# A change to a kernel

A Trainium2 kernel in raw Bass. Each change is traced through the code before it is run; then its result is given, and at the end why.

## The inputs

The reference program's inputs, by name, type and shape:

~~~text
x: float32 [12500, 64]
src: int32 [212500]
dst: int32 [212500]
edge_attr_32: float32 [212500, 32]
edge_type_200: int32 [212500]
L0_gnn_r: float32 [200, 64]
L0_gnn_W: float32 [64, 64]
L1_gnn_W1: float32 [64, 160]
L1_gnn_b1: float32 [64]
L1_gnn_W2: float32 [64, 64]
L1_gnn_b2: float32 [64]
L1_gnn_w_ih: float32 [192, 64]
L1_gnn_w_hh: float32 [192, 64]
L1_gnn_b_ih: float32 [192]
L1_gnn_b_hh: float32 [192]
L2_gnn_W1: float32 [64, 128]
L2_gnn_b1: float32 [128]
L2_gnn_W2: float32 [128, 64]
L2_gnn_b2: float32 [64]
L2_gnn_eps: float32 [1]
L3_gnn_W_l: float32 [64, 64]
L3_gnn_b_l: float32 [64]
L3_gnn_W_r: float32 [64, 64]
~~~

## The kernel

This version passes the check below. Parts that the changes do not touch are left out, as marked.

~~~python
from contextlib import ExitStack
import concourse.bass as bass
from concourse import mybir
ALU = mybir.AluOpType
ACT = mybir.ActivationFunctionType
AX_X = mybir.AxisListType.X
F32 = mybir.dt.float32
BF16 = mybir.dt.bfloat16
I32 = mybir.dt.int32
P = 128
N_NODES = 12500
N_EDGES = 212500
F = 64
EDGE_F = 32
HID = 128
J = 104
NP = J * P
JG = 4
GN = JG * P
# ... lines 20 to 22 left out
K = 8
ST = K * P
SUPERS = -(-N_EDGES // ST)
SUPERS += SUPERS % 2
HALF = SUPERS // 2
TILES = SUPERS * K
EP = TILES * P
PAD_NODE = N_NODES
JU = -(-(PAD_NODE + 1) // P)
# ... lines 32 to 34 left out
GT = 4
SPAN_GROUPS = GT * P
SPAN_ROWS = SHARE * SPAN_GROUPS
SPANS = -(-(-(-(EP + (SHARE - 1) * JU * P) // SPAN_ROWS)) // 4) * 4
SORTED_ROWS = SPANS * SPAN_ROWS
FILLS = 16
FILL_ROWS = SORTED_ROWS // (FILLS * P)
PACK2 = 2 * P
PACK = 2 * P
W = 80
ENDS = W + EDGE_F + 1
BASE_MAX = NP - P
EPS = 1e-5
# ... lines 48 to 53 stand in the diff
assert SPAN_GROUPS * SPANS * SHARE >= EP + (SHARE - 1) * JU * P and JU * P <= NP
assert SUPERS % RING == 0 and SPANS % RING == 0 and 0 < LAST_TILES <= K
assert GROUPS % 2 == 0 and J % CHUNKS == 0 and PAD_NODE + P <= NP <= PACK * W and HALF <= P
def need(eng, sem, value):
    if not (isinstance(value, int) and value <= 0):
        eng.wait_ge(sem, value)
def first_then_loop(eng, n):
    yield 0
    with eng.Fori(1, n) as i:
        yield i
def first_loop_last(eng, n):
    yield 0
    with eng.Fori(1, n - 1) as i:
        yield i
    yield n - 1
def tiles_of(s):
    return LAST_TILES if isinstance(s, int) and s == SUPERS - 1 else K
def gnn_kernel(nc, x_in, src_steps, src_rows, src_cols, dst_cols, edge_t, w0bd, w1ab, w1c, w2x, wihx, whx,
               w21, b21, w22, b22, eps_in, wl3, wr3b, out):
    with ExitStack() as ctx:
        def sb(c, name, shape, dt=F32):
            return c.enter_context(nc.sbuf_tensor(name, shape, dt))
        def psum(c, name, shape, dt=F32):
            return c.enter_context(nc.psum_tensor(name, shape, dt))
        def lasting_sem(name):
            return ctx.enter_context(nc.semaphore(name))
        stage_sems = []
        def sem(name):
            stage_sems.append(nc.alloc_semaphore(name=name))
            return stage_sems[-1]
# ... lines 84 to 94 left out
        lo_tab = nc.dram_tensor("lo_tab", [SUPERS + 1, ST], BF16).ap()
# ... lines 96 to 99 left out
        h_nm = sb(ctx, "h_nm", [P, J, F])
        acc_t = sb(ctx, "acc_t", [P, NP])
        dstf = sb(ctx, "dstf", [P, TILES + K])
# ... lines 103 to 105 left out
        base_all = sb(ctx, "base_all", [P, SUPERS + 1])
        meta = sb(ctx, "meta", [1, SUPERS], I32)
        meta_lag = sb(ctx, "meta_lag", [1, SUPERS], I32)
        cumx = sb(ctx, "cumx", [1, SUPERS], I32)
        ident = sb(ctx, "ident", [P, P])
        identb = sb(ctx, "identb", [P, P], BF16)
        iotab = sb(ctx, "iotab", [P, P], BF16)
        pidx = sb(ctx, "pidx", [P, 1])
# ... lines 114 to 128 left out
        def hold(eng, semaphore, value):
            if not (isinstance(value, int) and value <= 0):
                eng.wait_ge(semaphore, value)
                eng.sem_inc(passed, 1)
        sent = [lasting_sem(f"sent{r}") for r in range(RING)]
        idx = sb(ctx, "idx", [P, RING, K], I32)
# ... lines 135 to 141 left out
        class Norm:
# ... lines 143 to 159 left out
            def variance(self, dve, c):
# ... lines 161 to 164 left out
                dve.tensor_scalar(st[:, 3, cc], st[:, 2, cc], 1.0 / F, EPS, ALU.mult, ALU.add).then_inc(var_ready, 1)
            def rescale(self, dve, c):
# ... lines 167 to 170 left out
                dve.scalar_tensor_tensor(out=h_nm[:, cc, :], in0=h_nm[:, cc, :], scalar=0.0,
                                         in1=st[:, 1, cc, None].to_broadcast([P, width, F]), op0=ALU.max,
                                         op1=ALU.mult).then_inc(normed, 1)
# ... lines 174 to 184 left out
            def store(self, sp, table):
                for c, cc in enumerate(self.chunks):
                    sp.wait_ge(normed, self.chunks_before + c + 1)
                    sp.dma_start(by_node(table)[:, cc, :], h_nm[:, cc, :]).then_inc(table_stored, 16)
# ... lines 189 to 194 left out
        with ExitStack() as ph:
# ... lines 196 to 231 left out
            src_in, dst_in, x_loaded, w_loaded, biases_in = (
                sem("src_in"), sem("dst_in"), sem("x_loaded"), sem("w_loaded"), sem("biases_in"))
            iotas, zeros_ready, zeroed, idents = sem("iotas"), sem("zeros_ready"), sem("zeroed"), sem("idents")
            prep, fill_cleared, rows_in, rows_masked, lo_rows_ready, lo_stored, shares, shares_summed = (
                sem(n) for n in ("prep", "fill_cleared", "rows_in", "rows_masked", "lo_rows_ready", "lo_stored", "shares",
                                 "shares_summed"))
            ranges_ready, ranges_turned, range_cols, ranges_spread = (
                sem("ranges_ready"), sem("ranges_turned"), sem("range_cols"), sem("ranges_spread"))
            los, his, counted = sem("los"), sem("his"), sem("counted")
            zero_ready, his_coded, deg_ready, deg_rooted = (
                sem("zero_ready"), sem("his_coded"), sem("deg_ready"), sem("deg_rooted"))
            srcf_ready, dstf_ready, tails_set, pool_coded = (
                sem("srcf_ready"), sem("dstf_ready"), sem("tails_set"), sem("pool_coded"))
            b2_negated, gate_folded, gate_kept = sem("b2_negated"), sem("gate_folded"), sem("gate_kept")
            summed, mean_ready, x_centered, x_squared, x_rooted, rstd_ready, x_scaled = (
                sem("summed"), sem("mean_ready"), sem("x_centered"), sem("x_squared"), sem("x_rooted"), sem("rstd_ready"),
                sem("x_scaled"))
            dinv_ready, dinv_turned = sem("dinv_ready"), sem("dinv_turned")
            def stretch(eng, low, high):
                if low == 0:
                    yield 0
                    low = 1
                with eng.Fori(low, high) as i:
                    yield i
            with nc.Block() as block:
                @block.sync
                def _(sp):
# ... lines 259 to 268 left out
                    sp.dma_start(lo_tab[SUPERS:SUPERS + 1, :], rows_lo[0:1, 0, :]).then_inc(lo_stored, 16)
                    for c, end in enumerate(ends):
                        cc = slice(ends[c - 1] if c else 0, end)
                        sp.wait_ge(x_scaled, end)
                        sp.dma_start(by_node(u_tab)[:, cc, :], h_nm[:, cc, :]).then_inc(table_stored, 16)
# ... lines 274 to 342 left out
                def _(dve):
# ... lines 344 to 357 left out
                    def one_hots(low, high):
                        for i in stretch(dve, low, high):
                            for b in range(2):
                                u = 2 * i + b
                                tiles = bass.ds(u * UT, UT)
                                hold(dve, counted, u - 1)
                                dve.tensor_tensor(one_lo[:, b, :, :, :], iota_k[:, None, :, :].to_broadcast([P, K, P, 2]),
                                                  src_lo[:, tiles].rearrange("p (q k) -> p q k", k=2)[:, :, None, :]
                                                  .to_broadcast([P, K, P, 2]), ALU.is_equal).then_inc(los, 1)
                                dve.tensor_tensor(one_hi[:, b, :, :, :], iota_k[:, None, 0:JU, :].to_broadcast([P, K, JU, 2]),
                                                  hi_b[:, tiles].rearrange("p (q k) -> p q k", k=2)[:, :, None, :]
                                                  .to_broadcast([P, K, JU, 2]), ALU.is_equal).then_inc(his, 1)
# ... lines 370 to 510 left out
        def window_parts_of(s, eng, table=meta):
            word = eng.value_load(table[0:1, bass.ds(s, 1)], min_val=0, max_val=BASE_MAX * PACK + PACK - 1)
            return word // PACK, word % PACK
        def window_parts(i, b, eng, table=meta):
# ... lines 515 to 521 left out
        with ExitStack() as ph:
            rel = sb(ph, "rel", [P, 2, K])
# ... lines 524 to 547 left out
            win_x, rel_f, rel_ready, dst_spread, hot_ready, consts_set = (
# ... lines 549 to 798 left out
        with ExitStack() as ph:
# ... lines 800 to 803 left out
            hot = sb(ph, "hot0", [P, RING, GT, P])
# ... lines 805 to 815 left out
            ps_seg = psum(ph, "ps_seg0", [P, RING, 4, P])
            ps_iota = psum(ph, "ps_iota0", [P, 4, P])
            ps_base = psum(ph, "ps_base0", [P, 4 * P])
            landed = [sem(f"s0_landed{r}") for r in range(RING)]
            hot_ready = [sem(f"s0_hot_ready{b}") for b in range(2)]
# ... lines 821 to 829 left out
            with nc.Block() as block:
# ... lines 831 to 853 left out
                def _(dve):
                    def one_hots(r, base):
                        return dve.scalar_tensor_tensor(
                            out=hot[:, r, :, :], in0=ps_iota[:, 0:1, :].to_broadcast([P, GT, P]), scalar=base,
                            in1=kept_nodes[:, r, :, None].to_broadcast([P, GT, P]), op0=ALU.add, op1=ALU.is_equal)
# ... lines 859 to 882 left out
                    def add_pairs(i, r, s):
# ... lines 884 to 887 left out
                        if r % 2 == 0:
                            hold(dve, nodes_kept, s + 1)
                            one_hots(r, span_base[:, bass.ds(s, 1)]).then_inc(hot_ready[0], 1)
                    dve.tensor_copy(ps_iota[:, 0, :], iotab[:, :]).then_inc(iota_set, 1)
                    dve.memset(one_row[:, :], 1.0).then_inc(one_set, 1)
                    dve.memset(heads[:, SPANS:SPANS + 1], float(PAD_NODE)).then_inc(tail_set, 1)
                    dve.tensor_copy(iota_a[:, :], iotab[:, :]).then_inc(iota_set, 1)
                    dve.wait_ge(iota_set, 1)
                    dve.wait_ge(tail_set, 1)
                    dve.wait_ge(heads_in, 16)
                    dve.tensor_tensor(more_r[:, 0, :], heads[:, 1:SPANS + 1], heads[:, 0:SPANS],
                                      ALU.subtract).then_inc(meta_step, 1)
                    dve.wait_ge(meta_step, 1)
                    dve.tensor_scalar(more_r[:, 1, :], more_r[:, 0, :], 7, None, ALU.arith_shift_right).then_inc(meta_step, 1)
# ... lines 902 to 904 left out
                    dve.scalar_tensor_tensor(out=span_meta[:, :], in0=heads[:, 0:SPANS], scalar=float(PACK2),
                                             in1=head_rows[:, 0, :], op0=ALU.mult, op1=ALU.add).then_inc(meta_step, 1)
# ... lines 907 to 909 left out
                    dve.tensor_tensor(more_r[:, 0, :], head_rows[:, 1, :], head_rows[:, 0, :],
                                      ALU.subtract).then_inc(meta_step, 1)
# ... lines 912 to 925 left out
                def _(act):
                    act.wait_ge(iota_set, 2)
                    act.wait_ge(base_kept, 1)
                    for i in first_then_loop(act, SPAN_TURNS):
                        for r in range(RING):
# ... lines 931 to 933 left out
                            nc.scalar.activation(kept_nodes[:, r, :], landed_rows[:, r, :, 0, F],
                                                 ACT.Copy).then_inc(nodes_kept, 1)
# ... lines 936 to 950 left out
                            nc.scalar.activation(hot[:, r, :, :], off_sq[:, :, :], ACT.Relu, bias=1.0,
                                                 scale=-1.0).then_inc(hot_ready[1], 1)
                @block.tensor
                def _(pe):
# ... lines 955 to 959 left out
                    def further_products(b, s):
# ... lines 961 to 967 left out
                        pe.sem_inc(seg_past, 1)
# ... lines 969 to 986 left out
        with ExitStack() as ph:
# ... lines 988 to 997 left out
            out_ready, upd_ready, x_updated = (sem(f"n0_{n}") for n in ("out_ready", "upd_ready", "x_updated"))
            turned, turned_copied, ab_done, ab_copied = (
                sem(f"n0_{n}") for n in ("turned", "turned_copied", "ab_done", "ab_copied"))
            ab_out = [sem(f"n0_ab_out{b}") for b in range(3)]
            def chunk_of(g):
                return sum(g >= e for e in ends)
            with nc.Block() as block:
                @block.sync
                def _(sp):
                    load_first_indices(sp)
                    for g in range(GROUPS):
                        sp.wait_ge(ab_copied, g + 1)
                        for end, tab in enumerate((a_tab, b_tab)):
                            rows_of = tab[g * GN:(g + 1) * GN, :].rearrange("(j p) f -> p j f", p=P)
                            sp.dma_start(rows_of, ab[:, g % 3, end, :, :]).then_inc(ab_out[g % 3], 16)
# ... lines 1013 to 1015 left out
                def _(pool):
                    for g in range(GROUPS):
                        cols = slice(g * JG, (g + 1) * JG)
# ... lines 1019 to 1022 left out
                def _(dve):
                    for g in range(GROUPS):
# ... lines 1025 to 1027 left out
                        dve.tensor_tensor(upd[:, g % 3, :, :], ps_out[:, g % AB, 0:JG, :],
                                          dinv[:, g * JG:(g + 1) * JG, None].to_broadcast([P, JG, F]),
                                          ALU.mult).then_inc(upd_ready, 1)
                        for c, end in enumerate(ends[:-1]):
                            if g == end:
                                dve.wait_ge(x_updated, end)
                                norm.center(dve, c)
                            if g == end + 1:
                                norm.variance(dve, c)
                            if g == end + 3:
# ... lines 1038 to 1043 left out
                def _(pe):
# ... lines 1045 to 1052 left out
                    def turn_h(g):
# ... lines 1054 to 1056 left out
                        for q in range(2):
                            j = g * JG + 2 * q
                            last = pe.transpose(ps_ht[:, g % AB, q, :],
                                                h_nm[:, j:j + 2, :].rearrange("p a f -> p (a f)"), ident[:, :])
# ... lines 1061 to 1077 left out
                def _(act):
                    def keep_h(g):
# ... lines 1080 to 1082 left out
                        nc.scalar.activation(h_t[:, g % AB, :, :], ps_ht[:, g % AB, 0:2, :],
                                             ACT.Copy).then_inc(turned_copied, 1)
                    def keep_ends(g):
# ... lines 1086 to 1088 left out
                        nc.scalar.activation(ab[:, g % 3, :, :, :].rearrange("p e (q c) f -> p q e (c f)", c=2),
                                             ps_ab[:, g % AB, :, :].rearrange("p q (e m) -> p q e m", e=2),
                                             ACT.Copy).then_inc(ab_copied, 1)
                    for t in range(GROUPS + LAG + 2):
                        if LAG <= t < GROUPS + LAG:
                            keep_h(t - LAG)
                        if t >= LAG + 2:
                            keep_ends(t - LAG - 2)
                        for c, end in enumerate(ends[:-1]):
                            if t == end + 1:
                                norm.square(act, c)
                            if t == end + 3:
                                norm.root(act, c)
                        if t == GROUPS:
# ... lines 1103 to 1122 stand in the diff
        end_stage()
        with ExitStack() as ph:
            ends_of = sb(ph, "ends_of", [ENDS, RING, K, P])
            ends_w = sb(ph, "ends_w", [ENDS, RING, F])
            a_rows = sb(ph, "a_rows", [P, RING, K, F])
            pre = sb(ph, "pre", [P, 2, K, F])
            rel = sb(ph, "rel1", [P, 2, K])
# ... lines 1130 to 1132 left out
            hot = sb(ph, "hot1", [P, 2, K, W])
            act_rows = sb(ph, "act_rows", [P, 2, K, F + 1])
            ps_dst = psum(ph, "ps_dst1", [P, K, P])
            ps_pre = psum(ph, "ps_pre", [P, 2, K, F])
            ps_seg = psum(ph, "ps_seg1", [P, 2, 4, P])
            ps_iota = psum(ph, "ps_iota1", [P, 4, P])
            win_in, edge_in, landed = ([sem(f"l1_{n}{r}") for r in range(RING)] for n in ("win_in", "edge_in", "landed"))
            edge_w_in = sem("l1_edge_w_in")
            iota_set, cleared, ones_ready, win_x, rel_f, rel_ready, dst_spread, hot_t_ready, hot_ready = (
                sem(f"l1_{n}") for n in ("iota_set", "cleared", "ones_ready", "win_x", "rel_f", "rel_ready", "dst_spread",
                                         "hot_t_ready", "hot_ready"))
            relx_ready, dstx_spread, hotx_ready, prex_done, segx_hot, segx_done = (
                sem(f"l1_{n}") for n in ("relx_ready", "dstx_spread", "hotx_ready", "prex_done", "segx_hot", "segx_done"))
            pre_main, pre_done, pre_added, act_ready, seg_main, acc_done = (
                sem(f"l1_{n}") for n in ("pre_main", "pre_done", "pre_added", "act_ready", "seg_main", "acc_done"))
            with nc.Block() as block:
                @block.sync
                def _(sp):
                    for i in first_then_loop(sp, TURNS):
                        for r in range(RING):
                            s = RING * i + r
                            base, more = window_parts_of(s, sp)
                            if not isinstance(i, int):
                                hold(sp, landed[r], LANDED * i)
# ... lines 1157 to 1159 left out
                            sp.dma_start(ends_of[W:ENDS, r, :, :].rearrange("p k e -> p (k e)"), edge_t[:, bass.ds(s * ST, ST)]).then_inc(edge_in[r], 16)
                            sp.dma_start(ends_w[0:W, r, :], b_tab[bass.ds(base, W), :]).then_inc(win_in[r], 16)
                            with sp.If(more > 0):
                                seen = before(sp, s)
                                with sp.Fori(0, more) as w:
                                    hold(sp, pre_main, s + 1)
                                    hold(sp, prex_done, seen + w + 1)
                                    sp.dma_start(ends_w[0:W, r, :],
                                                 b_tab[bass.ds(further(sp, base, w), W), :]).then_inc(win_x, 16)
                                    hold(sp, win_x, (seen + w + 1) * 16)
                @block.gpsimd
                def _(pool):
                    gather_rows(pool, 1, a_tab, a_rows, landed, pre_added)
                @block.vector
                def _(dve):
                    def one_hots(b, offsets):
                        return dve.tensor_tensor(hot[:, b, :, :], ps_iota[:, 0:1, 0:W].to_broadcast([P, K, W]),
                                                 offsets[:, :, None].to_broadcast([P, K, W]), ALU.is_equal)
                    dve.tensor_copy(ps_iota[:, 0, :], iotab[:, :]).then_inc(iota_set, 1)
# ... lines 1179 to 1181 left out
                    dve.wait_ge(iota_set, 1)
                    dve.wait_ge(cleared, 2)
                    def relate(b, s):
                        need(dve, dst_spread, s - 1)
                        need(dve, hot_ready, s - 1)
                        dve.tensor_scalar(rel[:, b, :], dstf[:, bass.ds(s * K, K)], base_all[:, bass.ds(s, 1)], -1.0,
                                          ALU.subtract, ALU.max).then_inc(rel_f, 1)
                        dve.wait_ge(rel_f, s + 1)
                        dve.tensor_scalar(relb[:, b, :], rel[:, b, :], float(P), None, ALU.min).then_inc(rel_ready, 1)
                    def accumulate(b, s, base):
                        cols = acc_t[0:F + 1, bass.ds(base, W)]
                        need(dve, acc_done, s)
                        dve.wait_ge(seg_main, s + 1)
                        dve.tensor_tensor(cols, cols, ps_seg[0:F + 1, b, 0, 0:W], ALU.add).then_inc(acc_done, 1)
                    def further_sums(b, s):
                        base, more = window_parts_of(s, dve)
                        with dve.If(more > 0):
                            seen = before(dve, s)
                            hold(dve, acc_done, s + 1)
                            dve.tensor_copy(relx[:, :], rel[:, b, :])
                            dve.drain()
                            with dve.Fori(0, more) as w:
                                hold(dve, segx_done, seen + w + 1)
                                dve.tensor_scalar(relx[:, :], relx[:, :], -float(W), None, ALU.add)
                                dve.drain()
                                one_hots(b, relx).then_inc(segx_hot, 1)
                                hold(dve, segx_done, seen + w + 2)
                                far = acc_t[0:F + 1, bass.ds(further(dve, base, w), W)]
# ... lines 1210 to 1212 left out
                    for i in first_loop_last(dve, TURNS):
                        for r in range(RING):
# ... lines 1215 to 1219 left out
                            dve.tensor_scalar(ends_of[0:W, r, :, :], ps_dst[0:W, :, :], pidx[0:W, 0:1], None,
                                              ALU.is_equal).then_inc(hot_t_ready, 1)
                            need(dve, pre_done, s)
                            dve.wait_ge(rel_f, s + 1)
                            one_hots(b, rel[:, b, :]).then_inc(hot_ready, 1)
                            if not (isinstance(s, int) and s == 0):
                                accumulate(1 - b, s - 1, last_base)
                            with dve.If(more > 0):
# ... lines 1228 to 1231 left out
                                with dve.If(own_more > 0):
# ... lines 1233 to 1235 left out
                                    with dve.Fori(0, own_more) as w:
# ... lines 1237 to 1244 left out
                                        dve.tensor_scalar(ends_of[0:W, r, :, :], ps_dst[0:W, :, :], pidx[0:W, 0:1], None,
                                                          ALU.is_equal).then_inc(hotx_ready, 1)
# ... lines 1247 to 1251 left out
                            dve.wait_ge(landed[r], LANDED * i + 16 * tiles_of(s))
# ... lines 1253 to 1258 left out
                def _(pe):
                    def spread(b, s):
                        need(pe, hot_t_ready, s)
                        pe.wait_ge(rel_ready, s + 1)
# ... lines 1263 to 1266 left out
                    def sum_by_node(b, s):
                        need(pe, acc_done, s - 1)
                        pe.wait_ge(hot_ready, s + 1)
# ... lines 1270 to 1285 left out
                    for started in (dstx_spread, prex_done, segx_done):
                        pe.sem_inc(started, 1)
# ... lines 1288 to 1329 left out
                def _(act):
                    for r in range(RING):
                        act.dma_start(ends_w[W:ENDS, r, :], w1c).then_inc(edge_w_in, 16)
# ... lines 1333 to 1340 left out
        with ExitStack() as ph:
# ... lines 1342 to 1354 left out
            cnt_out, cnt_back, cnt_turned, cnt_copied, cnt_max = (
                sem(f"n2_{n}") for n in ("cnt_out", "cnt_back", "cnt_turned", "cnt_copied", "cnt_max"))
            h_turned, h_t_ready, g_done, rz_ready, rh, pre_n, n_ready, d1, d2, d3, x_done = (
                sem(f"n2_{n}") for n in ("h_turned", "h_t_ready", "g_done", "rz_ready", "rh", "pre_n", "n_ready", "d1",
                                         "d2", "d3", "x_done"))
            with nc.Block() as block:
# ... lines 1361 to 1395 left out
                def _(act):
                    def keep_turned(g):
# ... lines 1398 to 1400 left out
                        nc.scalar.activation(h_t[:, g % HBUF, :, :], ps_ht[:, g % HBUF, 0:2, :],
                                             ACT.Copy).then_inc(h_t_ready, 1)
# ... lines 1403 to 1410 left out
                    for g in range(GROUPS):
# ... lines 1412 to 1420 left out
                        for c, end in enumerate(ends[:-1]):
                            if g == end + 1:
                                norm.square(act, c)
                            if g == end + 3:
# ... lines 1425 to 1430 left out
                    nc.scalar.activation(cnt_n[:, :], ps_ht[:, 0, 2, 0:J], ACT.Copy).then_inc(cnt_copied, 1)
                @block.gpsimd
                def _(pool):
                    for g in range(GROUPS):
                        cols = slice(g * JG, (g + 1) * JG)
# ... lines 1436 to 1439 left out
                        pool.tensor_tensor(mix[:, b, :, :], h_nm[:, cols, :], new[:, b, :, :], ALU.subtract).then_inc(d1, 1)
                        pool.wait_ge(d1, g + 1)
                        pool.tensor_tensor(mix[:, b, :, :], mix[:, b, :, :], rz[:, b, :, F:2 * F], ALU.mult).then_inc(d2, 1)
# ... lines 1443 to 1445 left out
                def _(dve):
                    def update(g):
                        cols = slice(g * JG, (g + 1) * JG)
# ... lines 1449 to 1451 left out
                    for g in range(GROUPS):
# ... lines 1453 to 1456 left out
                        dve.tensor_tensor(cand[:, b, :, :], rz[:, b, :, 0:F], ps_g[:, b, :, 2 * F:3 * F],
                                          ALU.mult).then_inc(rh, 1)
# ... lines 1459 to 1463 left out
                        for c, end in enumerate(ends[:-1]):
                            if g == end + 1:
                                dve.wait_ge(x_done, end)
                                norm.center(dve, c)
                            if g == end + 2:
                                norm.variance(dve, c)
                            if g == end + 4:
# ... lines 1471 to 1475 left out
                    norm.rescale(dve, CHUNKS - 2)
                    norm.variance(dve, CHUNKS - 1)
                    norm.rescale(dve, CHUNKS - 1)
                    dve.wait_ge(cnt_copied, 1)
                    dve.tensor_scalar(rcnt[:, :], cnt_n[:, :], -1.0, 1.0, ALU.add, ALU.max).then_inc(cnt_max, 1)
                    dve.wait_ge(cnt_max, 1)
                    dve.reciprocal(rcnt[:, :], rcnt[:, :]).then_inc(cnt_max, 1)
# ... lines 1483 to 1490 stand in the diff
                ps_pair = psum(ph, f"ps_pair{layer}", [F, 4 * P])
                if layer == 2:
                    ps_bias = psum(ph, "ps_bias2", [P, 8, F])
                    bias_set, pair_staged, pair_turned, pair_added, bias_added = (
                        sem(f"l2_{n}") for n in ("bias_set", "pair_staged", "pair_turned", "pair_added", "bias_added"))
                if layer == 3:
                    h_pair_t = sb(ph, "h_pair_t3", [F + 1, 2 * P])
                    ps_own = psum(ph, "ps_own3", [P, 8, F])
# ... lines 1499 to 1504 stand in the diff
                                                   "seg_done", "acc_done", "segx_hot", "segx_done"))
# ... lines 1506 to 1521 stand in the diff
                            dve.wait_ge(bias_set, 1)
                        def add_own(i):
                            pair = bass.ds(2 * i, 2)
                            hold(dve, bias_added, i)
                            dve.tensor_tensor(x_nm[:, pair, :], x_nm[:, pair, :],
                                              ps_bias[:, 0:1, :].to_broadcast([P, 2, F]), ALU.add).then_inc(bias_added, 1)
                            own = acc_t[0:F, bass.ds(i * 2 * P, 2 * P)]
                            hold(dve, acc_done, RING * i + 3)
                            hold(dve, pair_added, i)
                            hold(dve, pair_turned, i + 1)
# ... lines 1532 to 1553 stand in the diff
                                hold(dve, acc_done, s)
                                hold(dve, seg_main, s + 1)
                                dve.tensor_tensor(cols, cols, ps_seg[0:F, b, 0, 0:W], ALU.add).then_inc(acc_done, 1)
                                with dve.If(more > 0):
                                    seen = before(dve, s)
# ... lines 1559 to 1574 stand in the diff
                                                     ACT.Copy).then_inc(pair_staged, 1)
# ... lines 1576 to 1581 stand in the diff
                                nc.scalar.activation(h_pair[:, :, :], h_nm[:, pair, :], ACT.Copy).then_inc(pair_staged, 1)
                                if isinstance(i, int):
                                    act.wait_ge(table_stored, 16 * CHUNKS * layer)
                                hold(act, pair_turned, i + 1)
                                hold(act, own_done, i)
                                nc.scalar.activation(h_pair_t[0:F, :], ps_pair[:, 0:2 * P],
                                                     ACT.Copy).then_inc(pair_t_ready, 1)
                                hold(act, own_done, i + 1)
                                nc.scalar.activation(h_nm[:, pair, :], ps_own[:, 0:2, :], ACT.Copy).then_inc(own_kept, 1)
                    @block.tensor
                    def _(pe):
                        def turn_pair(i):
                            hold(pe, pair_staged, i + 1)
                            hold(pe, pair_added if layer == 2 else pair_t_ready, i)
# ... lines 1596 to 1601 stand in the diff
                            for c in range(2):
                                last = pe.matmul(ps_own[:, c, :], h_pair_t[:, c * P:(c + 1) * P], wr3_sb[:, :],
                                                 start=True, stop=True)
                            last.then_inc(own_done, 1)
                        if layer == 3:
                            pe.wait_ge(ones_set, 1)
                        for i in first_loop_last(pe, TURNS):
                            for r in range(RING):
                                if r == 1:
                                    turn_pair(i)
                                if layer == 3 and r == 3:
                                    own_terms(i)
                                s = RING * i + r
# ... lines 1615 to 1625 stand in the diff
                                    seen = before(pe, s)
# ... lines 1627 to 1633 stand in the diff
        end_stage()
        edge_sums(2, h2_tab)
        end_stage()
        with ExitStack() as ph:
            HB = 3
            ends = (8, 16, 23, GROUPS)
            norm = Norm(ph, 3, smalls_before=8 * CHUNKS, bounds=[0] + [e * JG for e in ends])
            hid = sb(ph, "hid", [HID, HB, GN])
            ps_hid = psum(ph, "ps_hid", [HID, HB, GN])
            ps_out = psum(ph, "ps_out6", [P, 3, 8, F])
            hid_done, hid_ready, out_ready, x_done = (
                sem(f"n3_{n}") for n in ("hid_done", "hid_ready", "out_ready", "x_done"))
            with nc.Block() as block:
# ... lines 1647 to 1666 left out
                def _(act):
                    for g in range(GROUPS):
# ... lines 1669 to 1673 left out
                        for c, end in enumerate(ends[:-1]):
                            if g == end + 2:
                                norm.square(act, c)
                            if g == end + 4:
# ... lines 1678 to 1682 left out
                def _(dve):
                    for g in range(GROUPS):
                        cols = slice(g * JG, (g + 1) * JG)
# ... lines 1686 to 1688 left out
                        for c, end in enumerate(ends[:-1]):
                            if g == end:
                                dve.wait_ge(x_done, end)
                                norm.center(dve, c)
                            if g == end + 2:
                                norm.variance(dve, c)
                            if g == end + 4:
# ... lines 1696 to 1708 left out
        with ExitStack() as ph:
# ... lines 1710 to 1714 left out
            ps_l = psum(ph, "ps_l", [P, 4, GB, 2 * F])
            l_done, meaned, summed, x_done, stored = (
                sem(f"n4_{n}") for n in ("l_done", "meaned", "summed", "x_done", "stored"))
            with nc.Block() as block:
# ... lines 1719 to 1729 left out
                def _(dve):
# ... lines 1731 to 1735 left out
                    for g in range(NG):
# ... lines 1737 to 1740 left out
                        dve.tensor_tensor(lin[:, g % LIN, :, :], ps_l[:, g % 4, :, 0:F],
                                          rcnt[:, cols, None].to_broadcast([P, GB, F]), ALU.mult).then_inc(meaned, 1)
# ... lines 1743 to 1753 left out
                def _(sp):
                    first = 0
                    for end in ends:
                        cc = slice(first * GB, end * GB)
                        sp.wait_ge(x_done, end)
# ... lines 1759 to 1827 left out
~~~

## The check

Each version is built for the chip and then run in the instruction-level simulator with its race detector on. The run must end, and the outputs must be finite and agree with the reference within bounds. A version can fail by a data race, a semaphore race, a deadlock, NaN or inf, wrong values, a read of memory that it has not written, or a refusal by the build. The simulator fills memory that was never written with NaN and refuses most reads of bytes that still belong to an earlier tile.

## Change 1, to the kernel above

~~~diff
--- before.py
+++ after.py
@@ -48,6 +48,9 @@
 RING = 4
 TURNS = SUPERS // RING
 LANDED = 16 * K
+FOUND_R, FOUND_K = 2, K - 1
+FOUND_PARTS = 7
+FOUND_W = JU // FOUND_PARTS
 LAST_TILES = -(-N_EDGES // P) - (SUPERS - 1) * K
 assert ENDS <= P and W % 16 == 0 and all((y * (1024 // (W // 16) + 1)) >> 10 == 16 * y // W for y in range(NP // 16))
 assert SORTED_ROWS % (FILLS * P) == 0 and FILL_ROWS * ROW <= NP - 3 * ST and SUPERS * F == NP and SORTED_ROWS < 1 << 24
@@ -1103,20 +1106,24 @@
                             norm.square(act, CHUNKS - 1)
                         if t == GROUPS + 2:
                             norm.root(act, CHUNKS - 1)
-        def load_indices(sp, landed):
+        def load_indices(sp, landed, load_codes):
+            load_codes(1)
             with sp.Fori(1, TURNS) as i:
+                load_codes(i + 1)
                 for r in range(RING):
                     s = RING * i + r
-                    hold(sp, landed[r], LANDED * i)
+                    hold(sp, landed[r], (LANDED - 16) * i + 16 if r == FOUND_R else LANDED * i)
                     sp.dma_start(idx[:, r, :], src_steps[bass.ds(s, 1), :, :].rearrange("s p k -> p (s k)")
                                  ).then_inc(idx_in[r], 16)
-        def gather_rows(pool, layer, table, dest, landed, used):
+        def gather_rows(pool, layer, table, dest, landed, used, found=()):
             for i in first_loop_last(pool, TURNS):
                 for r in range(RING):
                     s = RING * i + r
                     hold(pool, used, s - RING + 1)
                     hold(pool, idx_in[r], 16 * TURNS * (layer - 1) + 16 * i + 16)
                     for k in range(tiles_of(s)):
+                        if (r, k) in found and not (isinstance(i, int) and i == 0):
+                            continue
                         pool.indirect_dma_start(
                             dest[:, r, k, :], None, table[:, :],
                             bass.IndirectOffsetOnAxis(ap=idx[:, r, k:k + 1], axis=0)).then_inc(landed[r], 16)
@@ -1483,8 +1490,8 @@
         def edge_sums(layer, table):
             with ExitStack() as ph:
                 rows_of = sb(ph, f"h_rows{layer}", [P, RING, K, F])
-                rel = sb(ph, f"rel{layer}", [P, K])
-                hot = sb(ph, f"hot{layer}", [P, 2, K, W])
+                rel = sb(ph, f"rel{layer}", [P, RING, K])
+                hot = sb(ph, f"hot{layer}", [P, RING, K, W])
                 ps_seg = psum(ph, f"ps_seg{layer}", [P, 2, 4, P])
                 ps_iota = psum(ph, f"ps_iota{layer}", [P, 4, P])
                 h_pair = sb(ph, f"h_pair{layer}", [P, 2, F])
@@ -1499,6 +1506,30 @@
                     ones_set, pair_staged, pair_turned, pair_t_ready, own_done, own_kept = (
                         sem(f"l3_{n}") for n in ("ones_set", "pair_staged", "pair_turned", "pair_t_ready", "own_done",
                                                  "own_kept"))
+                codes_i = sb(ph, f"codes_i{layer}", [P, 3, P], I32)
+                codes_f = sb(ph, f"codes_f{layer}", [P, 3, P])
+                window_of = sb(ph, f"window_of{layer}", [P, P], BF16)
+                window_no = sb(ph, f"window_no{layer}", [P, JU, 2], BF16)
+                node_hot = sb(ph, f"node_hot{layer}", [P, 2, FOUND_W, P], BF16)
+                h_parts = sb(ph, f"h_parts{layer}", [P, JU, 3 * F], BF16)
+                h_rest = sb(ph, f"h_rest{layer}", [P, -(-JU // 4), F])
+                ps_found = psum(ph, f"ps_found{layer}", [P, 512])
+                codes_in, codes_step, codes_placed, parts_high, parts_step, nodes_ready, nodes_used, found_done, found_kept = (
+                    sem(f"l{layer}_{n}") for n in ("codes_in", "codes_step", "codes_placed", "parts_high", "parts_step",
+                                                   "nodes_ready", "nodes_used", "found_done", "found_kept"))
+                part_bounds = [JU * g // 4 for g in range(5)]
+                def split_in(i, r):
+                    return (2 * r, 2 * r + 1) if isinstance(i, int) and i == 0 and r < 2 else ()
+                def found_in(i, r):
+                    if isinstance(i, int) and i == TURNS - 1:
+                        return ()
+                    if isinstance(i, int) and i == 0:
+                        return ((), (), (0, 1, 2, 3), (4, 5, 6))[r]
+                    return ((0, 1), (2, 3), (4, 5), (6,))[r]
+                def high_parts(act):
+                    for g in range(4):
+                        js = slice(part_bounds[g], part_bounds[g + 1])
+                        nc.scalar.activation(h_parts[:, js, 0:F], h_nm[:, js, :], ACT.Copy).then_inc(parts_high, 1)
                 landed = [sem(f"l{layer}_landed{r}") for r in range(RING)]
                 cleared, iota_set, rel_ready, hot_ready, seg_main, seg_done, acc_done, segx_hot, segx_done = (
                     sem(f"l{layer}_{n}") for n in ("cleared", "iota_set", "rel_ready", "hot_ready", "seg_main",
@@ -1506,16 +1537,64 @@
                 with nc.Block() as block:
                     @block.sync
                     def _(sp):
-                        load_indices(sp, landed)
+                        codes_of = src_rows.rearrange("c h e -> (c h) e")
+                        def load_codes(i):
+                            hold(sp, codes_placed, i - 1)
+                            at = bass.ds(nc.s_assert_within(RING * i + FOUND_R, 0, SUPERS - 1,
+                                                            skip_runtime_bounds_check_because="turns end with the last step")
+                                         if not isinstance(i, int) else RING * i + FOUND_R, 1)
+                            sp.dma_start(codes_i[:, 0, :], codes_of[at, FOUND_K * P:(FOUND_K + 1) * P].to_broadcast([P, P])
+                                         ).then_inc(codes_in, 16)
+                        load_indices(sp, landed, load_codes)
                     @block.gpsimd
                     def _(pool):
                         pool.wait_ge(table_stored, 16 * CHUNKS * layer)
-                        gather_rows(pool, layer, table, rows_of, landed, seg_done)
+                        gather_rows(pool, layer, table, rows_of, landed, seg_done, ((FOUND_R, FOUND_K),))
                     @block.vector
                     def _(dve):
-                        def one_hots(b, offsets):
-                            return dve.tensor_tensor(hot[:, b, :, :], ps_iota[:, 0:1, 0:W].to_broadcast([P, K, W]),
-                                                     offsets[:, :, None].to_broadcast([P, K, W]), ALU.is_equal)
+                        def one_hots(r):
+                            return dve.tensor_tensor(hot[:, r, :, :], ps_iota[:, 0:1, 0:W].to_broadcast([P, K, W]),
+                                                     rel[:, r, :, None].to_broadcast([P, K, W]), ALU.is_equal)
+                        def split_parts(g):
+                            js = slice(part_bounds[g], part_bounds[g + 1])
+                            rest = h_rest[:, 0:js.stop - js.start, :]
+                            high, mid, low = (h_parts[:, js, c * F:(c + 1) * F] for c in range(3))
+                            dve.wait_ge(parts_high, g + 1)
+                            need(dve, parts_step, 3 * g)
+                            dve.tensor_tensor(mid, h_nm[:, js, :], high, ALU.subtract).then_inc(parts_step, 1)
+                            dve.tensor_tensor(rest, h_nm[:, js, :], high, ALU.subtract).then_inc(parts_step, 1)
+                            dve.wait_ge(parts_step, 3 * g + 2)
+                            dve.tensor_tensor(low, rest, mid, ALU.subtract).then_inc(parts_step, 1)
+                        def place_codes(i):
+                            hold(dve, codes_in, 16 * i + 16)
+                            hold(dve, nodes_ready, FOUND_PARTS * i)
+                            dve.tensor_scalar(codes_i[:, 1, :], codes_i[:, 0, :], P - 1, None,
+                                              ALU.bitwise_and).then_inc(codes_step, 1)
+                            dve.tensor_scalar(codes_i[:, 2, :], codes_i[:, 0, :], 7, None,
+                                              ALU.arith_shift_right).then_inc(codes_step, 1)
+                            hold(dve, codes_step, 5 * i + 2)
+                            dve.tensor_copy(codes_f[:, 0:2, :], codes_i[:, 1:3, :]).then_inc(codes_step, 1)
+                            hold(dve, codes_step, 5 * i + 3)
+                            dve.tensor_scalar(codes_f[:, 2, :], codes_f[:, 0, :], pidx[:, 0:1], None,
+                                              ALU.is_equal).then_inc(codes_step, 1)
+                            hold(dve, codes_step, 5 * i + 4)
+                            dve.scalar_tensor_tensor(out=window_of[:, :], in0=codes_f[:, 1, :], scalar=1.0,
+                                                     in1=codes_f[:, 2, :], op0=ALU.add, op1=ALU.mult).then_inc(codes_step, 1)
+                            hold(dve, codes_step, 5 * i + 5)
+                            dve.sem_inc(codes_placed, 1)
+                        def node_columns(i, c):
+                            hold(dve, nodes_used, FOUND_PARTS * i + max(0, c - 1))
+                            dve.tensor_tensor(
+                                node_hot[:, c % 2, :, :].rearrange("p w (e k) -> p w e k", k=2),
+                                window_no[:, c * FOUND_W:(c + 1) * FOUND_W, None, :].to_broadcast([P, FOUND_W, P // 2, 2]),
+                                window_of.rearrange("p (e k) -> p e k", k=2)[:, None, :, :]
+                                .to_broadcast([P, FOUND_W, P // 2, 2]), ALU.is_equal).then_inc(nodes_ready, 1)
+                        def hot_columns(r, s):
+                            dve.tensor_scalar(rel[:, r, :], dstf[:, bass.ds(s * K, K)], base_all[:, bass.ds(s, 1)],
+                                              None, ALU.subtract).then_inc(rel_ready, 1)
+                            hold(dve, seg_done, s - RING + 1)
+                            hold(dve, rel_ready, s + 1)
+                            one_hots(r).then_inc(hot_ready, 1)
                         dve.tensor_copy(ps_iota[:, 0, :], iotab[:, :]).then_inc(iota_set, 1)
                         if layer == 2:
                             dve.tensor_copy(ps_bias[:, 0, :], b22_sb[:, :]).then_inc(bias_set, 1)
@@ -1532,22 +1611,30 @@
                             dve.scalar_tensor_tensor(out=own, in0=ps_pair[:, 0:2 * P], scalar=eps1[0:F, 0:1], in1=own,
                                                      op0=ALU.mult, op1=ALU.add).then_inc(pair_added, 1)
                             dve.wait_ge(pair_added, i + 1)
+                        dve.tensor_scalar(window_no[:, :, :], iotab[:, 0:JU, None].to_broadcast([P, JU, 2]), 1.0, None,
+                                          ALU.add).then_inc(iota_set, 1)
                         if layer == 3:
                             dve.memset(h_pair_t[F:F + 1, :], 1.0).then_inc(ones_set, 1)
                         dve.memset(acc_t[:, :], 0.0).then_inc(cleared, 1)
-                        dve.wait_ge(iota_set, 1)
+                        dve.wait_ge(iota_set, 2)
                         dve.wait_ge(cleared, 1)
-                        for i in first_then_loop(dve, TURNS):
+                        hot_columns(0, 0)
+                        for i in first_loop_last(dve, TURNS):
                             for r in range(RING):
                                 s = RING * i + r
                                 b = r % 2
+                                for g in split_in(i, r):
+                                    split_parts(g)
+                                for c in found_in(i, r):
+                                    if c == 0:
+                                        if isinstance(i, int):
+                                            dve.wait_ge(parts_step, 12)
+                                        place_codes(i)
+                                    node_columns(i, c)
                                 base, more = window_parts_of(s, dve)
-                                hold(dve, hot_ready, s)
-                                dve.tensor_scalar(rel[:, :], dstf[:, bass.ds(s * K, K)], base_all[:, bass.ds(s, 1)],
-                                                  None, ALU.subtract).then_inc(rel_ready, 1)
-                                hold(dve, seg_done, s - 1)
-                                hold(dve, rel_ready, s + 1)
-                                one_hots(b, rel).then_inc(hot_ready, 1)
+                                hold(dve, hot_ready, s + 1)
+                                if not (isinstance(s, int) and s == SUPERS - 1):
+                                    hot_columns((r + 1) % RING, s + 1)
                                 if layer == 2 and r == 3:
                                     add_own(i)
                                 cols = acc_t[0:F, bass.ds(base, W)]
@@ -1559,16 +1646,23 @@
                                     hold(dve, acc_done, s + 1)
                                     hold(dve, hot_ready, s + 1)
                                     with dve.Fori(0, more) as w:
-                                        dve.tensor_scalar(rel[:, :], rel[:, :], -float(W), None, ALU.add)
+                                        dve.tensor_scalar(rel[:, r, :], rel[:, r, :], -float(W), None, ALU.add)
                                         dve.drain()
-                                        one_hots(b, rel).then_inc(segx_hot, 1)
+                                        one_hots(r).then_inc(segx_hot, 1)
                                         hold(dve, segx_done, seen + w + 1)
                                         far = acc_t[0:F, bass.ds(further(dve, base, w), W)]
                                         dve.tensor_tensor(far, far, ps_seg[0:F, b, 0, 0:W], ALU.add)
                                         dve.drain()
+                                if FOUND_PARTS - 1 in found_in(i, r):
+                                    hold(dve, found_done, i + 1)
+                                    hold(dve, seg_done, RING * i + FOUND_R + 1)
+                                    dve.tensor_reduce(rows_of[:, FOUND_R, FOUND_K, :],
+                                                      ps_found[:, 0:3 * F].rearrange("p (c f) -> p f c", c=3), AX_X,
+                                                      ALU.add).then_inc(found_kept, 1)
                     if layer == 2:
                         @block.scalar
                         def _(act):
+                            high_parts(act)
                             for i in first_then_loop(act, TURNS):
                                 hold(act, pair_turned, i)
                                 nc.scalar.activation(h_pair[:, :, :], h_nm[:, bass.ds(2 * i, 2), :],
@@ -1576,6 +1670,7 @@
                     if layer == 3:
                         @block.scalar
                         def _(act):
+                            high_parts(act)
                             for i in first_then_loop(act, TURNS):
                                 pair = bass.ds(2 * i, 2)
                                 hold(act, pair_turned, i)
@@ -1596,6 +1691,18 @@
                             for c in range(2):
                                 last = pe.transpose(ps_pair[:, c * P:(c + 1) * P], h_pair[:, c, :], ident[:, :])
                             last.then_inc(pair_turned, 1)
+                        def find_rows(i, c):
+                            hold(pe, nodes_ready, FOUND_PARTS * i + c + 1)
+                            if c == 0:
+                                hold(pe, found_kept, i)
+                            for w in range(FOUND_W):
+                                j = c * FOUND_W + w
+                                last = pe.matmul(ps_found[:, 0:3 * F], node_hot[:, c % 2, w, :], h_parts[:, j, :],
+                                                 start=(j == 0), stop=(j == JU - 1))
+                            last.then_inc(nodes_used, 1)
+                            if c == FOUND_PARTS - 1:
+                                hold(pe, nodes_used, FOUND_PARTS * i + FOUND_PARTS)
+                                pe.sem_inc(found_done, 1)
                         def own_terms(i):
                             hold(pe, pair_t_ready, i + 1)
                             hold(pe, own_kept, i)
@@ -1615,11 +1722,17 @@
                                 b = r % 2
                                 word = pe.value_load(meta[0:1, bass.ds(s, 1)], min_val=0, max_val=BASE_MAX * PACK + PACK - 1)
                                 more = word % PACK
+                                for c in found_in(i, r):
+                                    find_rows(i, c)
                                 pe.wait_ge(hot_ready, s + 1)
                                 need(pe, acc_done, s - 1)
-                                pe.wait_ge(landed[r], LANDED * i + 16 * tiles_of(s))
+                                if r == FOUND_R:
+                                    hold(pe, found_kept, i)
+                                    pe.wait_ge(landed[r], (LANDED - 16) * i + LANDED)
+                                else:
+                                    pe.wait_ge(landed[r], LANDED * i + 16 * tiles_of(s))
                                 for k in range(K):
-                                    last = pe.matmul(ps_seg[0:F, b, 0, 0:W], rows_of[:, r, k, :], hot[:, b, k, :],
+                                    last = pe.matmul(ps_seg[0:F, b, 0, 0:W], rows_of[:, r, k, :], hot[:, r, k, :],
                                                      start=(k == 0), stop=(k == K - 1))
                                 last.then_inc(seg_main, 1)
                                 with pe.If(more > 0):
@@ -1627,7 +1740,7 @@
                                     with pe.Fori(0, more) as w:
                                         hold(pe, segx_hot, seen + w + 1)
                                         for k in range(K):
-                                            last = pe.matmul(ps_seg[0:F, b, 0, 0:W], rows_of[:, r, k, :], hot[:, b, k, :],
+                                            last = pe.matmul(ps_seg[0:F, b, 0, 0:W], rows_of[:, r, k, :], hot[:, r, k, :],
                                                              start=(k == 0), stop=(k == K - 1))
                                         last.then_inc(segx_done, 1)
                                 pe.drain().then_inc(seg_done, 1)
~~~

### Trace

1. Hunks in order.
- Constants: FOUND_R=2, FOUND_K=7, FOUND_PARTS=7, FOUND_W=JU//7.
- `load_indices`: adds `load_codes` calls and a new `landed[2]` threshold.
- `gather_rows`: skips tile (2,7) after turn 0.
- `rel` and `hot` get RING slots.
- New SBUF: `codes_i`, `codes_f`, `window_of`, `window_no`, `node_hot`, `h_parts`, `h_rest`. New PSUM: `ps_found`. Nine semaphores are added.
- DVE: split parts, place codes, node columns, `hot_columns` one step ahead, and a final reduce into `rows_of[:,2,7,:]`.
- ACT: `high_parts`. PE: `find_rows`, new landed wait, `hot[:, r]`.

2. Constants by hand. SUPERS=208, TURNS=52, HALF=104. JU=ceil(12501/128)=98, so FOUND_W=14 and 7*14=98 covers every j. LAST_TILES=1661-1656=5, on step 207, which is r=3, so r=2 always has 8 tiles.

3. Does `landed[2]` count correctly? Turn 0 adds 128 and each later turn adds 112. After i turns the total is 128+112(i-1)=112i+16, which is SP's threshold. PE waits for 112i+128: turn 0 is 128, turn 1 is 240=128+112, turn 51 is 5840=128+112*51. Each is the full total then possible, so partial DMA counts cannot meet it.

4. Are the ring slots of `hot` and `rel` safe? Step s+1 is built during s. `hold(dve, seg_done, s - RING + 1)` for step 4 waits for 1, meaning step 0 is through with slot 0; for step 100 it waits for 97, covering step 96. PE waits `hot_ready >= s+1`; `hot_columns(0, 0)` gives 1, and step 0 issues step 1's. Step 207 issues none. The extra-window branch changes `rel[:, r, :]` with a drain after it, and rewrites `hot[:, r]` only after `acc_done` s+1, hence after the main product. No overlap remains.

5. The split. Bounds are 0,24,49,73,98; the largest width is 25 and `h_rest` has 25. For g the waits are `parts_high` g+1, `parts_step` 3g, then 3g+2 before `low`. Twelve increments precede `place_codes(0)`. Could ACT in layer 3 overwrite `h_nm` pair 0 while DVE still splits it? ACT waits `own_done` 1; PE issues `own_terms(0)` at r=3, after `find_rows(0,0)` at r=2 waited for `nodes_ready`, which follows `parts_step` 12. That chain orders it.

6. Node columns. Slot is c%2. At c=0 or 1 the wait is nodes_used 7i, at c=2 it is 7i+1, at c=6 it is 7i+5. Slot 0's previous user (c=6 of the turn before) is covered by 7i. `window_of` is rewritten after `nodes_ready` 7i. The value j+1 is at most 98, exact in bf16, and a non-matching partition gives 0, which equals no window number. Three bf16 parts carry about 24 bits, so precision is not lost notably.

7. `ps_found[:, 0:192]` is one bank. Banks: ps_seg 2, ps_iota 1, ps_found 1, ps_pair 1, ps_bias or ps_own 1, in all 6 of 8. PE starts c=0 after `found_kept` i; DVE reduces after `found_done` i+1, which PE raises after `nodes_used` 7i+7. The page PSUM — Partial Sum Buffer asks for guarding by bank, and these waits do that for this bank. The reduce writes `rows_of` after seg_done 4i+3, and PE's next r=2 waits `found_kept`. Last turn: 51 reduces were made (i=0..50), and the wait is for 51.

8. Can DVE and PE block each other? At turn 0, r=2, DVE c=2 needs nodes_used 1. PE reaches r=2 after steps 0 and 1, whose hot columns are already issued. In middle turns PE's pieces at r match DVE's pieces at r. SP at turn i waits codes_placed i, given by DVE in turn i-1, whose indices are loaded already. No cycle appears.

9. SBUF grows by about 37632+7168+6400+3072+5120 plus small tiles, near 60 KB. The total cannot be formed from the printed lines.

10. `load_codes` by hand. The call before the loop is `load_codes(1)`: static row 4*1+2=6, no hold. `sp.Fori(1, TURNS)` runs i=1..51, since `first_loop_last` pairs `Fori(1, n - 1)` with a final `n - 1`. Inside stands `load_codes(i + 1)`:
- i=1: argument 2, row 10, hold codes_placed 1.
- i=25: argument 26, row 106, hold 25.
- i=50: argument 51, row 206, hold 50.
- i=51: argument 52, row 4*52+2=210, hold 51.
`place_codes` runs for turns 0..50, so codes_placed does reach 51 and the last DMA is released.

11. Is row 210 inside `codes_of`? The assertion in the code itself says `0, SUPERS - 1`, which is 207. The reason given, "turns end with the last step", is true of i but not of i+1. The runtime check of this assertion is skipped, so the assertion neither clamps nor stops it. `src_rows` has its shape in left-out lines; its "c h e" form and `HALF <= P` fit two halves of 104 rows by 1024, 208 rows. Row 210, columns 896..1023, then lies beyond the end of the tensor, and the DMA reads there.

12. Does anyone consume that 52nd load? `place_codes(50)` needs codes_in 816=51*16; no wait reaches 832. So no wait on `codes_in` takes this DMA's count when the stage ends. If its read were tolerated, its increments of `codes_in` and its write of `codes_i` would not be ordered by any printed wait on `codes_in` with `end_stage()`, whose lines are left out. That may be a second, later fault.

13. Weighing. Counts, slots, banks and the split hold up. The extra load at turn 51 of layer 2 happens on every schedule, with an address three rows past the last allowed one. An out-of-bounds access is forecast as first met; an unordered semaphore clear is the runner-up, and a refusal for space or for the range remains possible.

Verdict before the run: it reads memory that it has not written, or goes out of bounds (chance of passing: 17 in 100).

### Result

The version read memory that it had not written, or went out of bounds.

~~~text
OOBError: RegAP byte_offset=863744 out of bounds for memref src_rows with byte size max_offset=851968
~~~

## Trying a fix

Steps 10 and 11 found it. With 4-byte codes, `863744` is (210 * 1024 + 896) * 4 and `851968` is 208 * 1024 * 4. The repair must stop `load_codes` at argument 51 while indices still load for turn 51; peeling that turn also removes step 12's extra DMA.

~~~diff
--- before.py
+++ after.py
@@ -1108,7 +1108,5 @@
                             norm.root(act, CHUNKS - 1)
         def load_indices(sp, landed, load_codes):
-            load_codes(1)
-            with sp.Fori(1, TURNS) as i:
-                load_codes(i + 1)
+            def load_turn(i):
                 for r in range(RING):
                     s = RING * i + r
@@ -1116,4 +1114,9 @@
                     sp.dma_start(idx[:, r, :], src_steps[bass.ds(s, 1), :, :].rearrange("s p k -> p (s k)")
                                  ).then_inc(idx_in[r], 16)
+            load_codes(1)
+            with sp.Fori(1, TURNS - 1) as i:
+                load_codes(i + 1)
+                load_turn(i)
+            load_turn(TURNS - 1)
         def gather_rows(pool, layer, table, dest, landed, used, found=()):
             for i in first_loop_last(pool, TURNS):
~~~

The loop now runs i=1..50, so the code rows are 6, 10 up to 206, and 51 loads match `place_codes(0)` to `place_codes(50)`. Turn 51 still loads its four index rows behind the same `landed` counts, now with static values. Layers 2 and 3 share the cure. What the first fault may have hidden is wrong values from the code layout, which rests on left-out lines, or a race at the end of a stage; neither shows in the printed waits. Chance of passing: 77 in 100.

The patched version passed the check.

The run confirms that the peeled turn ends the out-of-bounds read and that nothing failed behind it: neither wrong values nor a race at the end of a stage, the two risks that the forecast named. The patched version was not run on a chip. The patch cures the fault in both layers and keeps the prefetch one turn ahead. It gives up none of the change, and the printed code shows no other place to mend.

## Why change 1 failed

The rule is that every row a DMA reads or writes must lie inside its tensor. A load made one turn ahead keeps to it if it stops one trip before its loop ends, or if the tensor has rows for the extra trip. Here the code's own bound, 0 to `SUPERS - 1`, leaves no such rows, and the message bears it out. Before the change the loop addressed rows by `i` alone, so its highest step was `RING * 51 + 3` = 207, the last one.

A chip would be given the same DMA, with an address past `src_rows` in DRAM. The Trainium skill (Debugging Trainium Hangs) says a DMA to an invalid address can abort, but whether this address is invalid is not settled. Not run on a chip.

The trace in hindsight. The forecast was right, and steps 10 and 11 decided it. Step 11 inferred 208 rows of 1024 from the "c h e" form and `HALF <= P`, since the shape lines are left out, and the size in the message agrees with it.

Step 12's possible second fault, the load whose count in `codes_in` nothing waits for before `end_stage()`, rested partly on left-out lines and was not what the run reported. The patched version does not have it: it makes 51 loads a layer, and `place_codes(50)` waits for all of them. Step 9 left the SBUF total open. The patched version has the same buffers, so space is settled, as is the check's acceptance of the slot, bank and `landed` accounting in steps 3 to 8.

To carry over. When a change prefetches for turn i+1 inside a loop over turns, put the last i into the address and compare it with the tensor's extent, and count loads against consumers. Treat the stated reason for a skipped bounds check as a claim to recompute for the shifted index.
